# A change to a kernel

A Trainium2 kernel in Tile. Each change is traced through the code before it is run; then its result is given, and at the end why.

## The inputs

From the reference program:

~~~python
kernel_name = 'mk_seq_preln_d2_jaxref_r8_b7c2e4'
~~~

The reference program's inputs, by name, type and shape:

~~~text
L0_attn_x: float32 [8, 1024, 128]
L0_attn_Wq: float32 [256, 128]
L0_attn_Wkv_down: float32 [64, 128]
L0_attn_Wk_up: float32 [256, 64]
L0_attn_Wv_up: float32 [256, 64]
L0_attn_Wo: float32 [128, 256]
L0_ffn_gate_w: float32 [14, 128]
L0_ffn_w1: float32 [14, 128, 256]
L0_ffn_b1: float32 [14, 256]
L0_ffn_w2: float32 [14, 256, 128]
L0_ffn_b2: float32 [14, 128]
L1_attn_Wq: float32 [128, 128]
L1_attn_Wk: float32 [128, 128]
L1_attn_Wv: float32 [128, 128]
L1_attn_Wo: float32 [128, 128]
L1_ffn_router_w: float32 [8, 128]
L1_ffn_W1: float32 [8, 128, 512]
L1_ffn_b1: float32 [8, 512]
L1_ffn_W2: float32 [8, 512, 128]
L1_ffn_b2: float32 [8, 128]
~~~

## The kernel

This version passes the check below. Parts that the changes do not touch are left out, as marked.

~~~python
from contextlib import ExitStack
import concourse.bass as bass
import concourse.tile as tile
from concourse import mybir
# ... lines 5 to 10 stand in the diff
PSUM = bass.MemoryType.PSUM
P = 128
NB = 8
T = 1024
D = 128
CPB = T // P
NCHUNK = NB * CPB
LN_EPS = 1e-5
HD0 = 32
SCALE0 = HD0 ** -0.5
# ... lines 21 to 26 stand in the diff
E1, F1 = 8, 512
K1 = F1 // P
CAP1 = 1280
STEPS1 = 29
NOT_AN_EXPERT = 1000.0
BLK = 512
# ... lines 33 to 44 stand in the diff
    keep = ctx.enter_context(tc.tile_pool(name="keep", bufs=1))
    stat = ctx.enter_context(tc.tile_pool(name="stat", bufs=2))
    xs = []
    for b in range(NB):
        xb = keep.tile([P, CPB, D], F32, name=f"x{b}", tag=f"x{b}")
        xs.append(xb)
    nc.sync.dma_start(out=xs[0], in_=x[0].rearrange("(c p) d -> p c d", p=P))
    cst = keep.tile([P, C_END], F32, name="cst")
    nc.scalar.dma_start(out=cst, in_=consts)
    ident = cst[:, C_ID:C_ID + P]
    causal = cst[:, C_CAUS:C_CAUS + P]
    below = cst[:, C_LOW:C_LOW + P]
    blockdiag = cst[:, C_BD:C_BD + H1 * VW]
    headmask = cst[:, C_HM:C_HM + 4]
    scanmask = cst[:, C_SCAN:C_SCAN + NCHUNK]
    ones = keep.tile([P, P], F32, name="ones")
# ... lines 61 to 67 stand in the diff
        st = stat.tile([P, CPB, 6], F32, name="bnst")
        for c in range(CPB):
            nc.vector.bn_stats(st[:, c, :], xs[b][:, c, :])
            nc.vector.bn_aggr(mvs[b][:, c, :], st[:, c, :])
        ve = stat.tile([P, CPB], F32, name="ve")
        nc.vector.tensor_scalar(ve, mvs[b][:, :, 1], LN_EPS, None, ALU.add)
        nc.gpsimd.tensor_tensor(rstds[b], ve, mhalf, ALU.pow)
    def ln_apply(dst, b, c):
        nc.vector.tensor_scalar(
            dst, xs[b][:, c, :], mvs[b][:, c, 0:1], rstds[b][:, c:c + 1], ALU.subtract, ALU.mult
        )
    def ln_pieces(b, work, psum, ptag):
        xn = []
        def first():
            ln_stats(b)
            xn.append(work.tile([P, CPB, D], F32, name="xn"))
        def half(h):
            tp = psum.tile([P, CPK, P], F32, name="tp", tag=ptag)
            for i in range(CPK):
                c = h * CPK + i
                ln_apply(xn[0][:, c, :], b, c)
                nc.tensor.transpose(tp[:, i, :], xn[0][:, c, :], ident)
            nc.vector.tensor_copy(xT[b][:, h * BLK:(h + 1) * BLK], tp.rearrange("p c t -> p (c t)"))
        return [first, lambda: half(0), lambda: half(1)]
    def probabilities(b, w_sb, ne, psum, ptag):
        lg = psum.tile([P, CPB, ne], F32, name="lg", tag=ptag)
        for c in range(CPB):
            nc.tensor.matmul(
                lg[:, c, :], lhsT=xT[b][:, c * P:(c + 1) * P], rhs=w_sb, start=True, stop=True
            )
        shape = [P, CPB, ne]
        mx = stat.tile([P, CPB], F32, name="mx")
        nc.vector.tensor_reduce(mx, lg, AX.X, ALU.max)
        pr = stat.tile(shape, F32, name="pr", tag=f"pr{ne}")
        nc.vector.tensor_tensor(pr, lg, mx.unsqueeze(2).to_broadcast(shape), ALU.subtract)
        nc.scalar.activation(pr, pr, AF.Exp)
        sm = stat.tile([P, CPB], F32, name="sm")
        nc.vector.tensor_reduce(sm, pr, AX.X, ALU.add)
# ... lines 106 to 112 stand in the diff
        cand = stat.tile(shape, F32, name="cand", tag=f"cand{ne}")
        nc.vector.tensor_tensor(cand, pr, pm.unsqueeze(2).to_broadcast(shape), ALU.is_equal)
# ... lines 115 to 130 stand in the diff
        wkd_sb = wts.tile([P, R0], F32, name="wkd_sb")
        nc.scalar.dma_start(out=wkd_sb, in_=wkd)
        wku_sb = wts.tile([R0, 2 * P], F32, name="wku_sb")
        nc.scalar.dma_start(out=wku_sb, in_=wku)
        wq_sb = wts.tile([P, 2 * P], F32, name="wq_sb")
        nc.scalar.dma_start(out=wq_sb, in_=wq)
        wvu_sb = wts.tile([R0, 8 * HD0], F32, name="wvu_sb")
        nc.scalar.dma_start(out=wvu_sb, in_=wvu)
        wo0_sb = wts.tile([P, 2, D], F32, name="wo0_sb")
        nc.scalar.dma_start(out=wo0_sb, in_=wo0.rearrange("(g p) d -> p g d", p=P))
        gate_sb = wts.tile([P, E0], F32, name="gate_sb")
        nc.scalar.dma_start(out=gate_sb, in_=gate)
        ones_h = wts.tile([P, P], BF16, name="ones_h")
# ... lines 144 to 157 stand in the diff
                        xn[0][:, c, :], xs[b][:, c, :], mvs[b][:, c, 0:1], rstds[b][:, c:c + 1],
                        ALU.subtract, ALU.mult,
                    )
            def half(h):
                tp = bank((P, CPK, P), "tp")
                for i in range(CPK):
                    nc.tensor.transpose(tp[:, i, :], xn[0][:, h * CPK + i, :], ident)
                nc.scalar.copy(xT[b][:, h * BLK:(h + 1) * BLK], tp.rearrange("p c t -> p (c t)"))
            return [first, lambda: half(0), lambda: half(1)]
        def prep_batch(b):
            kvls[b] = kvl = work.tile([R0, T], F32, name="kvl")
            vs[b] = v = work.tile([P, CPB, 8 * HD0], F32, name="v")
            outs[b] = work.tile([P, 2, T], F32, name="outT")
            def latent(h):
                ps = bank(name="lat")
                cols = slice(h * BLK, (h + 1) * BLK)
                nc.tensor.matmul(ps[:R0, :], lhsT=wkd_sb, rhs=xT[b][:, cols], start=True, stop=True)
                nc.scalar.copy(kvl[:, cols], ps[:R0, :])
            def values(c2):
                ps = bank((P, 2, 8 * HD0), "val")
                for i in range(2):
                    c = 2 * c2 + i
                    nc.tensor.matmul(
                        ps[:, i, :], lhsT=kvl[:, c * P:(c + 1) * P], rhs=wvu_sb, start=True, stop=True
# ... lines 182 to 188 stand in the diff
        def prep_group(n):
# ... lines 190 to 205 stand in the diff
                r = slice(32 * h, 32 * h + 32)
                ps = bank(name="big")
                nc.tensor.matmul(
                    ps, lhsT=qTs[n][r, qc * P:(qc + 1) * P], rhs=kTs[n][r, kb * BLK:(kb + 1) * BLK],
                    start=True, stop=True,
# ... lines 211 to 222 stand in the diff
            nc.vector.tensor_tensor(parts[2], rest, parts[1], ALU.subtract)
            for i in range(3):
                for h in range(4):
                    row = 32 * h + i
                    nc.sync.dma_start(
                        out=nbs[n][row:row + 1, qb * BLK:(qb + 1) * BLK].rearrange("o (c t) -> o c t", c=CPK),
                        in_=parts[i][CPK * h:CPK * (h + 1), :],
                    )
        def scores(n, qb, kc, hp, e):
            cols = slice(qb * BLK, (qb + 1) * BLK)
            for h in (2 * hp, 2 * hp + 1):
                r = slice(32 * h, 32 * h + 32)
                r3 = slice(32 * h, 32 * h + 3)
                st = bank(name="st")
                nc.tensor.matmul(st, lhsT=ones_h[r3, :], rhs=nbs[n][r3, cols], start=True, stop=False)
                nc.tensor.matmul(
                    st, lhsT=kTs[n][r, kc * P:(kc + 1) * P], rhs=qTs[n][r, cols], start=False, stop=True
# ... lines 240 to 242 left out
        def weigh(n, qb, kc, e, den):
            b, g = divmod(n, 2)
            key = (n, qb, den)
            if kc == 0:
                vds[key] = pvd.tile([P, BLK], F32, name="den" if den else "num")
            for h in range(4):
                c0 = (4 * g + h) * HD0
                nc.tensor.matmul(
                    vds[key][32 * h:32 * h + 32, :],
                    lhsT=ones[:, :HD0] if den else vs[b][:, kc, c0:c0 + HD0], rhs=e[:, h, :],
                    start=kc == 0, stop=kc == CPB - 1,
                )
            if kc == CPB - 1:
                s = work.tile([P, BLK], F32, name="dens" if den else "nums")
                nc.scalar.copy(s, vds.pop(key))
                if den:
                    top = tops.pop()
                    def divide(i):
                        cols = slice(i * 64, (i + 1) * 64)
                        nc.vector.reciprocal(s[:, cols], s[:, cols])
                        nc.gpsimd.tensor_tensor(
                            outs[b][:, g, qb * BLK + i * 64:qb * BLK + (i + 1) * 64], top[:, cols], s[:, cols],
                            ALU.mult,
                        )
                    return [lambda i=i: divide(i) for i in range(BLK // 64)]
                tops.append(s)
            return []
        def finish_batch(b):
            def project(h):
                ps = bank((P, CPK, D), "op")
                for i in range(CPK):
                    c = h * CPK + i
                    for g in range(2):
                        nc.tensor.matmul(
                            ps[:, i, :], lhsT=outs[b][:, g, c * P:(c + 1) * P], rhs=wo0_sb[:, g, :],
                            start=g == 0, stop=g == 1,
# ... lines 279 to 302 stand in the diff
            qc, kb, hp = u // 4, (u // 2) % 2, u % 2
            largest(n, qc, kb, 1 - hp)
        for piece in prep_batch(0) + prep_group(0):
            piece()
        more = prep_group(1)
        for u in range(len(HALF)):
            smax_step(0, u)
            if u % 16 == 15:
# ... lines 311 to 314 left out
        for n in range(NG):
            b, g = divmod(n, 2)
            pieces = []
            if g == 0 and b + 1 < NB:
# ... lines 319 to 323 left out
            if n + 2 < NG:
                pieces.append(None)
            done, queue = 0, []
            for p in pieces:
                queue += prep_group(n + 2) if p is None else list(p)
            for u, (qb, kc, hp) in enumerate(HALF):
                if hp == 0:
                    e = work.tile([P, 4, BLK], F32, name="e", bufs=3)
# ... lines 332 to 336 left out
                if weighing is not None:
                    dividing += weigh(*weighing, den=hp == 1)
                if dividing:
                    dividing.pop(0)()
                if hp == 1:
                    weighing = (n, qb, kc, e)
                upto = (u + 1) * len(queue) // len(HALF)
                for piece in queue[done:upto]:
                    piece()
                done = upto
        weigh(*weighing, den=False)
        for piece in weigh(*weighing, den=True):
            piece()
# ... lines 350 to 424 stand in the diff
    w1_sb, w2_sb = [], []
    for e in range(E1):
        t = late.tile([P, F1], F32, name=f"W1_{e}", tag=f"W1_{e}")
        nc.sync.dma_start(out=t, in_=w1b[e])
        w1_sb.append(t)
        t = late.tile([P, K1, D], F32, name=f"W2_{e}", tag=f"W2_{e}")
        nc.sync.dma_start(out=t, in_=w2b[e].rearrange("(k p) d -> p k d", p=P))
        w2_sb.append(t)
    b1_sb = late.tile([P, E1, K1], F32, name="B1_sb")
    nc.scalar.dma_start(out=b1_sb, in_=b1b)
    b2_sb = late.tile([E1, D], F32, name="B2_sb")
    nc.scalar.dma_start(out=b2_sb, in_=b2b)
    b2_0 = late.tile([P, D], F32, name="B2_0")
    nc.scalar.dma_start(out=b2_0, in_=b2b[0:1, :].to_broadcast([P, D]))
    with ExitStack() as ph:
        wts = ph.enter_context(tc.tile_pool(name="c_w", bufs=1))
        work = ph.enter_context(tc.tile_pool(name="c_work", bufs=2))
        pa = ph.enter_context(tc.tile_pool(name="c_pa", bufs=4, space=PSUM))
        po = ph.enter_context(tc.tile_pool(name="c_po", bufs=2, space=PSUM))
        pm = ph.enter_context(tc.tile_pool(name="c_pm", bufs=2, space=PSUM))
        wq_sb = wts.tile([P, D], F32, name="wq1_sb")
        nc.scalar.dma_start(out=wq_sb, in_=wq1)
        wkv_sb = wts.tile([P, 2 * D], F32, name="wkv1_sb")
        nc.scalar.dma_start(out=wkv_sb, in_=wkv1)
        wo_sb = wts.tile([P, D], F32, name="wo1_sb")
        nc.scalar.dma_start(out=wo_sb, in_=wo1)
        router_sb = wts.tile([P, E1], F32, name="router_sb")
        nc.scalar.dma_start(out=router_sb, in_=router)
        def linear_attention(b):
            for piece in ln_pieces(b, work, pm, "pm"):
                piece()
            qT = work.tile([P, T], F32, name="qT1")
            kT = work.tile([P, T], F32, name="kT1")
            for h in range(2):
                cols = slice(h * BLK, (h + 1) * BLK)
                for dst, w in ((qT, wq_sb), (kT, wkv_sb[:, :D])):
                    ps = pm.tile([P, BLK], F32, name="ps", tag="pm")
                    nc.tensor.matmul(ps, lhsT=w, rhs=xT[b][:, cols], start=True, stop=True)
                    nc.vector.tensor_scalar(dst[:, cols], ps, 0.0, FEPS, ALU.max, ALU.add)
            qm = work.tile([P, 4, T], F32, name="qm", bufs=1)
            for j in range(4):
                nc.vector.tensor_scalar(qm[:, j, :], qT, headmask[:, j:j + 1], None, ALU.mult)
            state = work.tile([P, H1 * VW], F32, name="state", bufs=3)
            nc.gpsimd.memset(state, 0.0)
            for h in range(2):
                att = work.tile([P, CPK, D], F32, name="att")
                for i in range(CPK):
                    c = h * CPK + i
                    cols = slice(c * P, (c + 1) * P)
                    ps = pm.tile([P, 2 * D], F32, name="ps", tag="pm")
                    nc.tensor.matmul(ps, lhsT=xT[b][:, cols], rhs=wkv_sb, start=True, stop=True)
                    kk = work.tile([P, D], F32, name="kk")
                    nc.vector.tensor_scalar(kk, ps[:, :D], 0.0, FEPS, ALU.max, ALU.add)
                    va = work.tile([P, H1, VW], F32, name="va")
                    nc.gpsimd.memset(va[:, :, HD1:VW], 1.0)
                    nc.scalar.copy(
                        va[:, :, :HD1], ps[:, D:].rearrange("p (h m) -> p h m", h=H1)
                    )
                    am = work.tile([P, H1, P], F32, name="am")
                    for g in range(4):
                        r = slice(32 * g, 32 * g + 32)
                        a = pa.tile([P, 4, P], F32, name="a")
                        nc.tensor.matmul(a, lhsT=kT[r, cols], rhs=qm[r, :, cols], start=True, stop=True)
                        nc.vector.tensor_tensor(
                            am[:, 4 * g:4 * g + 4, :], a,
                            causal.unsqueeze(1).to_broadcast([P, 4, P]), ALU.mult,
                        )
                    o = po.tile([P, H1, VW], F32, name="o")
                    nc.tensor.matmul(
                        o.rearrange("p h m -> p (h m)"), lhsT=qT[:, cols], rhs=state,
# ... lines 495 to 501 left out
                    if c < CPB - 1:
                        ps = pm.tile([P, H1 * VW], F32, name="ps", tag="pm")
# ... lines 504 to 506 left out
                        add = work.tile([P, H1 * VW], F32, name="add")
                        nc.vector.tensor_tensor(add, ps, blockdiag, ALU.mult)
                        after = work.tile([P, H1 * VW], F32, name="state", bufs=3)
                        nc.gpsimd.tensor_tensor(after, state, add, ALU.add)
                        state = after
                    z = work.tile([P, H1], F32, name="z")
                    nc.vector.tensor_scalar(z, o[:, :, HD1], FEPS, None, ALU.add)
                    nc.vector.reciprocal(z, z)
                    nc.vector.tensor_tensor(
                        att[:, i, :].rearrange("p (h m) -> p h m", h=H1), o[:, :, :HD1],
                        z.unsqueeze(2).to_broadcast([P, H1, HD1]), ALU.mult,
                    )
# ... lines 519 to 525 stand in the diff
                    nc.tensor.matmul(py[:, i, :], lhsT=attT[:, i, :], rhs=wo_sb, start=True, stop=True)
                xv = xs[b][:, h * CPK:(h + 1) * CPK, :]
                nc.vector.tensor_tensor(xv, py, xv, ALU.add)
        def route(b):
            for piece in ln_pieces(b, work, pm, "pm"):
                piece()
            pr = probabilities(b, router_sb, E1, pm, "pm")
            top = first_of_largest(pr, E1, cst[:, C_I8:C_I8 + E1], ohs[b])
            nc.vector.tensor_tensor(
# ... lines 535 to 541 stand in the diff
        route(NB - 1)
    with ExitStack() as ph:
        res = ph.enter_context(tc.tile_pool(name="d_res", bufs=1))
        work = ph.enter_context(tc.tile_pool(name="d_work", bufs=2))
        ph_ps = ph.enter_context(tc.tile_pool(name="d_ph", bufs=4, space=PSUM))
        py_ps = ph.enter_context(tc.tile_pool(name="d_py", bufs=2, space=PSUM))
        pc_ps = ph.enter_context(tc.tile_pool(name="d_pc", bufs=2, space=PSUM))
        ys = [res.tile([P, CPK, D], F32, name=f"y{i}", tag=f"y{i}") for i in range(NBLK)]
        y0s = [res.tile([P, CPK, D], F32, name=f"y0{i}", tag=f"y0{i}") for i in range(NBLK)]
        def hidden1(blk, e):
            b, h = divmod(blk, 2)
            g = work.tile([P, K1, BLK], F32, name="h")
            for k in range(K1):
                ps = ph_ps.tile([P, BLK], F32, name="ph")
                nc.tensor.matmul(
                    ps, lhsT=w1_sb[e][:, k * P:(k + 1) * P],
                    rhs=xT[b][:, h * BLK:(h + 1) * BLK], start=True, stop=True,
                )
                if k % 2:
                    nc.vector.tensor_scalar(g[:, k, :], ps, b1_sb[:, e, k:k + 1], 0.0, ALU.add, ALU.max)
                else:
                    nc.scalar.activation(g[:, k, :], ps, AF.Relu, bias=b1_sb[:, e, k:k + 1])
            return g
        def output1(blk, e, g):
            b, h = divmod(blk, 2)
            y = ys[blk]
            if e == 0:
# ... lines 569 to 575 stand in the diff
                    nc.tensor.matmul(pb[:, i, :], lhsT=ohT[:, i, :], rhs=b2_sb, start=True, stop=True)
                nc.scalar.copy(y, pb)
            py = py_ps.tile([P, CPK, D], F32, name="py")
            for i in range(CPK):
                for k in range(K1):
                    nc.tensor.matmul(
                        py[:, i, :], lhsT=g[:, k, i * P:(i + 1) * P], rhs=w2_sb[e][:, k, :],
                        start=k == 0, stop=k == K1 - 1,
                    )
            if e == 0:
                nc.vector.tensor_tensor(
                    y0s[blk], py, b2_0.unsqueeze(1).to_broadcast([P, CPK, D]), ALU.add
                )
            for i in range(CPK):
                nc.vector.scalar_tensor_tensor(
                    y[:, i, :], py[:, i, :], ohs[b][:, h * CPK + i, e:e + 1], y[:, i, :],
                    ALU.mult, ALU.add,
                )
        full = [P, E1, NCHUNK]
        thr = res.tile([P, E1], F32, name="thr")
        nc.vector.memset(thr, 0.0)
        cmp = res.tile(full, F32, name="cmp")
        def wide(t):
            return t.unsqueeze(2).to_broadcast(full)
        def count(t):
            n = work.tile([P, E1], F32, name="n")
            nc.vector.tensor_reduce(n, t, AX.X, ALU.add)
            ps = pc_ps.tile([P, E1], F32, name="pc", tag="pc")
            nc.tensor.matmul(ps, lhsT=ones, rhs=n, start=True, stop=True)
            return ps
        def narrow(i):
            bit = 0.5 ** i
            cand = work.tile([P, E1], F32, name="candidate")
            nc.vector.tensor_scalar(cand, thr, bit, None, ALU.add)
            nc.vector.tensor_tensor(cmp, pv, wide(cand), ALU.is_ge)
            n = count(cmp)
            up = work.tile([P, E1], F32, name="up")
            nc.vector.tensor_scalar(up, n, float(CAP1), bit, ALU.is_ge, ALU.mult)
            nc.vector.tensor_tensor(thr, thr, up, ALU.add)
        kept = res.tile([P, NCHUNK], F32, name="kept")
        drop = res.tile([P, NCHUNK], F32, name="drop")
        def decide():
# ... lines 618 to 621 left out
            at = res.tile(full, F32, name="at")
            nc.vector.tensor_tensor(at, pv, wide(thr), ALU.is_equal)
            flat = "p e c -> p (e c)"
            before = pc_ps.tile(full, F32, name="pc", tag="pc")
            nc.tensor.matmul(before.rearrange(flat), lhsT=below, rhs=at.rearrange(flat), start=True, stop=True)
            total = pc_ps.tile(full, F32, name="pc", tag="pc")
# ... lines 628 to 638 left out
            nc.vector.tensor_scalar(cmp, pv, 0.0, None, ALU.is_gt)
            nc.vector.tensor_tensor(above, above, cmp, ALU.mult)
            nc.vector.tensor_reduce(kept, above.rearrange("p e c -> p c e"), AX.X, ALU.add)
            nc.vector.tensor_scalar(drop, kept, -1.0, 1.0, ALU.mult, ALU.add)
        last = None
        n = 0
        for blk in range(NBLK):
            for e in range(E1):
                g = hidden1(blk, e)
                if last is not None:
                    output1(*last)
                last = (blk, e, g)
# ... lines 651 to 656 left out
        output1(*last)
        for blk in range(NBLK):
            b, h = divmod(blk, 2)
            for i in range(CPK):
                c = h * CPK + i
                xv = xs[b][:, c, :]
                cc = b * CPB + c
                nc.vector.scalar_tensor_tensor(
                    xv, ys[blk][:, i, :], kept[:, cc:cc + 1], xv, ALU.mult, ALU.add
                )
                nc.vector.scalar_tensor_tensor(
                    xv, y0s[blk][:, i, :], drop[:, cc:cc + 1], xv, ALU.mult, ALU.add
                )
            nc.sync.dma_start(
                out=out[b, h * BLK:(h + 1) * BLK, :].rearrange("(c p) d -> p c d", p=P),
                in_=xs[b][:, h * CPK:(h + 1) * CPK, :],
            )
def _constants(np):
    c = np.zeros((P, C_END), np.float32)
    p = np.arange(P)
    c[:, C_ID:C_ID + P] = np.eye(P)
    c[:, C_CAUS:C_CAUS + P] = p[None, :] >= p[:, None]
    c[:, C_LOW:C_LOW + P] = p[:, None] < p[None, :]
    c[:, C_BD:C_BD + H1 * VW] = np.repeat(p[:, None] // HD1 == np.arange(H1)[None, :], VW, axis=1)
    c[:, C_HM:C_HM + 4] = (p[:, None] // HD1) % 4 == np.arange(4)[None, :]
# ... lines 682 to 687 stand in the diff
    import concourse.bacc as bacc
    from concourse.bass_utils import run_bass_kernel_spmd
    a = {k: np.asarray(v) for k, v in inputs.items()}
    given = {
        "x": a["L0_attn_x"],
        "wq": a["L0_attn_Wq"].T,
        "wkd": a["L0_attn_Wkv_down"].T,
        "wku": a["L0_attn_Wk_up"].T,
# ... lines 696 to 705 stand in the diff
        "router": a["L1_ffn_router_w"].T,
        "w1b": a["L1_ffn_W1"],
        "b1b": a["L1_ffn_b1"].reshape(E1, K1, P).transpose(2, 0, 1),
        "w2b": a["L1_ffn_W2"],
        "b2b": a["L1_ffn_b2"],
        "consts": _constants(np),
    }
    nc = bacc.Bacc("TRN2", target_bir_lowering=False, num_devices=1)
    arrays, args = {}, []
    for name, v in given.items():
        v = np.ascontiguousarray(v)
        arrays[f"in_{name}"] = v
        args.append(nc.dram_tensor(f"in_{name}", v.shape, mybir.dt.from_np(v.dtype), kind="ExternalInput").ap())
    args.append(nc.dram_tensor("out_x", (NB, T, D), F32, kind="ExternalOutput").ap())
# ... lines 720 to 723 left out
~~~

## The check

Each version is built for the chip and then run in the instruction-level simulator with its race detector on. The run must end, and the outputs must be finite and agree with the reference within bounds. A version can fail by a data race, a semaphore race, a deadlock, NaN or inf, wrong values, a read of memory that it has not written, or a refusal by the build. The simulator fills memory that was never written with NaN and refuses most reads of bytes that still belong to an earlier tile. Tile gives a tile its slot at its first write; tiles of one tag take their slots in the order in which the code first writes them, while other ready work may be reordered; a deadlock over slots is found when the kernel is built. The race detector takes semaphore waits and drains, with what follows from them, as order. Queue order serves between TensorE's matmuls and transposes, except in the row-tile case below; on another engine it does not order a compute instruction's write after an earlier compute instruction's read, whatever the distance. It also counts as data races, when nothing orders them, two engines on one PSUM bank and 32-partition quadrant, reads included; two matmuls from different row tiles of one tiling mode into one bank and quadrant; and two Pool instructions in which different Q7 cores both read or both write the same 16 partitions, the cores being counted from each operand's start partition. A wait on an engine's compute instruction covers its earlier compute instructions. Most reads of SBUF or PSUM bytes last written under another tensor's name are refused, padding included.

## Change 1, to the kernel above

~~~diff
--- before.py
+++ after.py
@@ -5,6 +5,7 @@
 from concourse._compat import with_exitstack
 F32 = mybir.dt.float32
 BF16 = mybir.dt.bfloat16
+U32 = mybir.dt.uint32
 AF = mybir.ActivationFunctionType
 ALU = mybir.AluOpType
 AX = mybir.AxisListType
@@ -21,6 +22,14 @@
 R0 = 64
 E0, F0 = 14, 256
 K0 = F0 // P
+CAP0 = NB * T
+TW0 = 256
+TI0 = TW0 // P
+NT0 = 2 * NB * T // TW0 + E0
+REG0 = TW0 + CAP0
+ROWS0 = E0 * REG0 + TW0
+B_W1, B_W2, B_B1, B_B2 = 0, F0, F0 + K0 * D, F0 + K0 * D + K0
+B_END = B_B2 + D
 H1, HD1 = 16, 8
 VW = HD1 + 1
 FEPS = 1e-6
@@ -33,12 +42,15 @@
 CPK = BLK // P
 NBLK = NB * T // BLK
 C_ID, C_CAUS, C_LOW, C_BD, C_HM, C_I14, C_I8, C_SCAN = 0, 128, 256, 384, 528, 532, 546, 554
-C_END = 618
+C_E0 = 618
+C_TW = C_E0 + E0 + 1
+C_J = C_TW + CAP0 // TW0
+C_END = C_J + NT0
 @with_exitstack
 def tile_two_layers(
     ctx: ExitStack,
     tc: tile.TileContext,
-    x, wq, wkd, wku, wvu, wo0, gate, w1a, b1a, w2a, b2a,
+    x, wq, wkd, wku, wvu, wo0, gate, blob0,
     wq1, wkv1, wo1, router, w1b, b1b, w2b, b2b, consts, out,
 ):
     nc = tc.nc
@@ -61,7 +73,7 @@
     nc.gpsimd.memset(ones, 1.0)
     mhalf = keep.tile([P, CPB], F32, name="mhalf")
     nc.gpsimd.memset(mhalf, -0.5)
-    xT = [keep.tile([P, T], F32, name=f"xT{b}", tag=f"xT{b}") for b in range(NB)]
+    xT = [None] * NB
     mvs = [keep.tile([P, CPB, 2], F32, name=f"mv{b}", tag=f"mv{b}") for b in range(NB)]
     rstds = [keep.tile([P, CPB], F32, name=f"rs{b}", tag=f"rs{b}") for b in range(NB)]
     def ln_stats(b):
@@ -106,7 +118,7 @@
         nc.vector.reciprocal(sm, sm)
         nc.vector.tensor_tensor(pr, pr, sm.unsqueeze(2).to_broadcast(shape), ALU.mult)
         return pr
-    def first_of_largest(pr, ne, indices, oh):
+    def first_of_largest(pr, ne, indices, oh, fi=None):
         shape = [P, CPB, ne]
         pm = stat.tile([P, CPB], F32, name="pm")
         nc.vector.tensor_reduce(pm, pr, AX.X, ALU.max)
@@ -115,16 +127,28 @@
         nc.vector.scalar_tensor_tensor(
             cand, cand, -NOT_AN_EXPERT, indices.unsqueeze(1).to_broadcast(shape), ALU.mult, ALU.add
         )
-        fi = stat.tile([P, CPB], F32, name="fi")
+        if fi is None:
+            fi = stat.tile([P, CPB], F32, name="fi")
         nc.vector.tensor_reduce(fi, cand, AX.X, ALU.min)
         nc.vector.tensor_tensor(oh, cand, fi.unsqueeze(2).to_broadcast(shape), ALU.is_equal)
         return pm
     layer0 = ctx.enter_context(ExitStack())
-    walls = layer0.enter_context(tc.tile_pool(name="walls", bufs=1))
-    wall = [walls.tile([P, CPB, E0], F32, name=f"wall{b}", tag=f"wall{b}") for b in range(NB)]
+    routes = layer0.enter_context(tc.tile_pool(name="routes", bufs=1))
+    dram = ctx.enter_context(tc.tile_pool(name="dram", bufs=1, space=bass.MemoryType.DRAM))
+    rows_in = dram.tile([ROWS0, D], F32, name="rows_in")
+    rows_out = dram.tile([NT0 * TW0, D], F32, name="rows_out")
+    chosen = routes.tile([P, 2, NB, CPB], F32, name="chosen")
+    shares = routes.tile([P, 2, NB, CPB], F32, name="shares")
+    ranks = routes.tile([P, 2, NB, CPB], F32, name="ranks")
+    counts = routes.tile([P, E0], F32, name="counts")
+    nc.gpsimd.memset(counts, 0.0)
+    found = routes.tile([P, NB, 2, CPB], U32, name="found")
+    layer0w = ctx.enter_context(ExitStack())
+    blob = layer0w.enter_context(tc.tile_pool(name="blob", bufs=1)).tile([P, E0, B_END], F32, name="blob")
     with ExitStack() as ph:
         wts = ph.enter_context(tc.tile_pool(name="a_w", bufs=1))
         work = ph.enter_context(tc.tile_pool(name="a_work", bufs=2))
+        stat0 = ph.enter_context(tc.tile_pool(name="a_stat", bufs=2))
         sc = ph.enter_context(tc.tile_pool(name="a_sc", bufs=6, space=PSUM))
         pvd = ph.enter_context(tc.tile_pool(name="a_pvd", bufs=1, space=PSUM))
         ph.enter_context(tc.manual_schedule(engines={mybir.EngineType.PE}))
@@ -144,14 +168,26 @@
         nc.gpsimd.memset(ones_h, 1.0)
         for b in range(1, NB):
             nc.sync.dma_start(out=xs[b], in_=x[b].rearrange("(c p) d -> p c d", p=P))
+        nc.sync.dma_start(out=blob, in_=blob0)
+        nil = work.tile([P, TI0 * D], F32, name="nil", tag="nums")
+        nc.gpsimd.memset(nil, 0.0)
+        nc.gpsimd.dma_start(
+            out=rows_in[:E0 * REG0, :].rearrange("(e r) d -> e r d", e=E0)[:, :TW0, :].rearrange(
+                "e (p i) d -> p e (i d)", i=TI0
+            ),
+            in_=nil.unsqueeze(1).to_broadcast([P, E0, TI0 * D]),
+        )
+        nc.gpsimd.dma_start(
+            out=rows_in[E0 * REG0:, :].rearrange("(p i) d -> p (i d)", i=TI0), in_=nil
+        )
         kvls, vs, outs = {}, {}, {}
         qTs, kTs, nmps, nbs = {}, {}, {}, {}
         def bank(shape=(P, BLK), name="sc"):
             return sc.tile(list(shape), F32, name=name, tag="sc")
-        def ln_pieces0(b):
-            xn = []
+        def ln_pieces0(b, xn):
             def first():
                 ln_stats(b)
+                xT[b] = work.tile([P, T], F32, name="xT")
                 xn.append(work.tile([P, CPB, D], F32, name="xn"))
                 for c in range(CPB):
                     nc.gpsimd.tensor_scalar(
@@ -182,7 +218,7 @@
                     )
                 nc.scalar.copy(v[:, 2 * c2:2 * c2 + 2, :], ps)
             return (
-                ln_pieces0(b)
+                ln_pieces0(b, [])
                 + [lambda h=h: latent(h) for h in range(2)]
                 + [lambda c2=c2: values(c2) for c2 in range(CPB // 2)]
             )
@@ -190,16 +226,16 @@
             b, g = divmod(n, 2)
             qTs[n] = qT = work.tile([P, T], F32, name="qT", bufs=3)
             kTs[n] = kT = work.tile([P, T], F32, name="kT", bufs=3)
-            nmps[n] = stat.tile([P, 4, CPB, 2], F32, name="nmp")
+            nmps[n] = stat0.tile([P, 4, CPB, 2], F32, name="nmp")
             nbs[n] = work.tile([P, T], BF16, name="nb")
             def project(dst, w, src, h):
                 cols = slice(h * BLK, (h + 1) * BLK)
                 ps = bank(name="prj")
-                nc.tensor.matmul(ps, lhsT=w[:, g * P:(g + 1) * P], rhs=src[:, cols], start=True, stop=True)
+                nc.tensor.matmul(ps, lhsT=w[:, g * P:(g + 1) * P], rhs=src[b][:, cols], start=True, stop=True)
                 nc.scalar.copy(dst[:, cols], ps)
             return [
                 lambda dst=dst, w=w, src=src, h=h: project(dst, w, src, h)
-                for h in range(2) for dst, w, src in ((qT, wq_sb, xT[b]), (kT, wku_sb, kvls[b]))
+                for h in range(2) for dst, w, src in ((qT, wq_sb, xT), (kT, wku_sb, kvls))
             ]
         def largest(n, qc, kb, hp):
             for h in (2 * hp, 2 * hp + 1):
@@ -211,12 +247,12 @@
                 )
                 nc.vector.tensor_reduce(nmps[n][:, h, qc, kb:kb + 1], ps, AX.X, ALU.max, negate=True)
         def spread(n, qb):
-            nm = stat.tile([P, 4, CPK], F32, name="nm")
+            nm = stat0.tile([P, 4, CPK], F32, name="nm")
             nc.vector.tensor_reduce(nm, nmps[n][:, :, qb * CPK:(qb + 1) * CPK, :], AX.X, ALU.min)
             ps = bank(name="nmt")
             nc.tensor.transpose(ps[:4 * CPK, :P], nm.rearrange("p h c -> p (h c)"), ident)
-            parts = [stat.tile([4 * CPK, P], BF16, name=f"part{i}") for i in range(3)]
-            rest = stat.tile([4 * CPK, P], F32, name="rest_m")
+            parts = [stat0.tile([4 * CPK, P], BF16, name=f"part{i}") for i in range(3)]
+            rest = stat0.tile([4 * CPK, P], F32, name="rest_m")
             nc.vector.tensor_copy(parts[0], ps[:4 * CPK, :P])
             nc.vector.tensor_tensor(rest, ps[:4 * CPK, :P], parts[0], ALU.subtract)
             nc.vector.tensor_copy(parts[1], rest)
@@ -279,24 +315,60 @@
                         )
                 xv = xs[b][:, h * CPK:(h + 1) * CPK, :]
                 nc.vector.tensor_tensor(xv, ps, xv, ALU.add)
+            xn, picked = [], []
             def weights():
                 pr = probabilities(b, gate_sb, E0, sc, "sc")
                 shape = [P, CPB, E0]
                 i14 = cst[:, C_I14:C_I14 + E0]
-                oh1 = stat.tile(shape, F32, name="oh1")
-                oh2 = stat.tile(shape, F32, name="oh2")
-                p1 = first_of_largest(pr, E0, i14, oh1)
-                rest = stat.tile(shape, F32, name="rest")
+                oh1 = stat0.tile(shape, F32, name="oh1")
+                oh2 = stat0.tile(shape, F32, name="oh2", bufs=1)
+                picked.extend((oh1, oh2))
+                p1 = first_of_largest(pr, E0, i14, oh1, chosen[:, 0, b, :])
+                rest = stat0.tile(shape, F32, name="rest", bufs=1)
                 nc.vector.scalar_tensor_tensor(rest, oh1, -2.0, pr, ALU.mult, ALU.add)
-                p2 = first_of_largest(rest, E0, i14, oh2)
-                s = stat.tile([P, CPB], F32, name="s12")
+                p2 = first_of_largest(rest, E0, i14, oh2, chosen[:, 1, b, :])
+                s = stat0.tile([P, CPB], F32, name="s12")
                 nc.vector.tensor_tensor(s, p1, p2, ALU.add)
                 nc.vector.tensor_scalar(s, s, 1e-10, None, ALU.max)
                 nc.vector.reciprocal(s, s)
-                nc.vector.tensor_tensor(oh1, oh1, oh2, ALU.add)
-                nc.vector.tensor_tensor(oh1, oh1, pr, ALU.mult)
-                nc.vector.tensor_tensor(wall[b], oh1, s.unsqueeze(2).to_broadcast(shape), ALU.mult)
-            return [lambda: project(0), lambda: project(1)] + ln_pieces0(b) + [weights]
+                for k, p in enumerate((p1, p2)):
+                    nc.vector.tensor_tensor(shares[:, k, b, :], p, s, ALU.mult)
+            def places():
+                shape = [P, CPB, E0]
+                flat = "p c e -> p (c e)"
+                both = stat0.tile(shape, F32, name="rest", bufs=1)
+                nc.vector.tensor_tensor(both, picked[0], picked[1], ALU.add)
+                ahead = stat0.tile(shape, F32, name="ahead", bufs=1)
+                nc.vector.tensor_copy(ahead[:, 0, :], counts)
+                for c in range(CPB - 1):
+                    nc.vector.tensor_tensor(ahead[:, c + 1, :], ahead[:, c, :], both[:, c, :], ALU.add)
+                nc.vector.tensor_tensor(counts, ahead[:, CPB - 1, :], both[:, CPB - 1, :], ALU.add)
+                ps = bank(shape, "rk")
+                nc.tensor.matmul(
+                    ps.rearrange(flat), lhsT=below, rhs=both.rearrange(flat), start=True, stop=False
+                )
+                nc.tensor.matmul(
+                    ps.rearrange(flat), lhsT=ones, rhs=ahead.rearrange(flat), start=False, stop=True
+                )
+                at = stat0.tile([P, 2, CPB], U32, name="at")
+                for k in range(2):
+                    pick = stat0.tile(shape, F32, name="cand", tag=f"cand{E0}")
+                    nc.vector.tensor_tensor(pick, ps, picked[k], ALU.mult)
+                    nc.vector.tensor_reduce(ranks[:, k, b, :], pick, AX.X, ALU.add)
+                    to = stat0.tile([P, CPB], F32, name="to")
+                    nc.vector.scalar_tensor_tensor(
+                        to, chosen[:, k, b, :], float(REG0), ranks[:, k, b, :], ALU.mult, ALU.add
+                    )
+                    nc.vector.tensor_scalar(at[:, k, :], to, float(TW0), None, ALU.add)
+                for c in range(CPB):
+                    for k in range(2):
+                        ins = nc.gpsimd.indirect_dma_start(
+                            out=rows_in, out_offset=bass.IndirectOffsetOnAxis(ap=at[:, k, c:c + 1], axis=0),
+                            in_=xn[0][:, c, :], in_offset=None,
+                        )
+                        tc.declare_no_dep(ins.ins, group="rows_in", reason="rows are distinct")
+                        tc.add_to_no_dep_group("rows_in", ins.ins)
+            return [lambda: project(0), lambda: project(1)] + ln_pieces0(b, xn) + [weights, places]
         NG = 2 * NB
         HALF = [(qb, kc, hp) for qb in range(2) for kc in range(CPB) for hp in range(2)]
         def smax_step(n, u):
@@ -350,75 +422,139 @@
         for piece in finish_batch(NB - 1):
             piece()
     with ExitStack() as ph:
-        wts = ph.enter_context(tc.tile_pool(name="b_w", bufs=1))
+        tab = ph.enter_context(tc.tile_pool(name="b_tab", bufs=1))
         work = ph.enter_context(tc.tile_pool(name="b_work", bufs=2))
-        ph_ps = ph.enter_context(tc.tile_pool(name="b_ph", bufs=2, space=PSUM))
-        py_ps = ph.enter_context(tc.tile_pool(name="b_py", bufs=3, space=PSUM))
-        b1_sb = wts.tile([P, E0, K0], F32, name="b1_sb")
-        nc.scalar.dma_start(out=b1_sb, in_=b1a)
-        b2_sb = wts.tile([E0, D], F32, name="b2_sb")
-        nc.scalar.dma_start(out=b2_sb, in_=b2a)
-        w1_sb, w2_sb = [], []
-        for e in range(E0):
-            t = wts.tile([P, F0], F32, name=f"w1_{e}", tag=f"w1_{e}")
-            nc.sync.dma_start(out=t, in_=w1a[e])
-            w1_sb.append(t)
-            t = wts.tile([P, K0, D], F32, name=f"w2_{e}", tag=f"w2_{e}")
-            nc.sync.dma_start(out=t, in_=w2a[e].rearrange("(k p) d -> p k d", p=P))
-            w2_sb.append(t)
-        accs = {}
-        def hidden0(blk, e):
-            b, h = divmod(blk, 2)
-            g = work.tile([P, K0, BLK], F32, name="g", bufs=3)
-            ps = ph_ps.tile([P, K0, BLK], F32, name="ph")
+        px = ph.enter_context(tc.tile_pool(name="b_px", bufs=2, space=PSUM))
+        ph_ps = ph.enter_context(tc.tile_pool(name="b_ph", bufs=3, space=PSUM))
+        py_ps = ph.enter_context(tc.tile_pool(name="b_py", bufs=2, space=PSUM))
+        pc = ph.enter_context(tc.tile_pool(name="b_pc", bufs=1, space=PSUM))
+        tot = pc.tile([P, E0], F32, name="tot")
+        nc.tensor.matmul(tot, lhsT=ones, rhs=counts, start=True, stop=True)
+        per = CAP0 // TW0
+        grid = tab.tile([P, E0, per], F32, name="grid")
+        nc.vector.tensor_tensor(
+            grid, tot.unsqueeze(2).to_broadcast([P, E0, per]),
+            cst[:, C_TW:C_TW + per].unsqueeze(1).to_broadcast([P, E0, per]), ALU.is_gt,
+        )
+        tiles = tab.tile([P, E0], F32, name="tiles")
+        nc.vector.tensor_reduce(tiles, grid, AX.X, ALU.add)
+        base = tab.tile([P, E0], F32, name="base")
+        upto = tab.tile([P, E0], F32, name="upto")
+        nc.vector.tensor_tensor_scan(upto, ones[:, :E0], tiles, 0.0, ALU.mult, ALU.add)
+        jshape = [1, NT0, E0]
+        past = tab.tile(jshape, F32, name="past")
+        nc.vector.tensor_tensor(
+            past, upto[0:1].unsqueeze(1).to_broadcast(jshape),
+            cst[0:1, C_J:C_J + NT0].unsqueeze(2).to_broadcast(jshape), ALU.is_le,
+        )
+        ej = tab.tile([1, NT0], F32, name="ej")
+        nc.vector.tensor_reduce(ej, past, AX.X, ALU.add)
+        nc.vector.tensor_scalar(ej, ej, float(E0 - 1), None, ALU.min)
+        exp_j = tab.tile([1, NT0], mybir.dt.int32, name="exp_j")
+        nc.vector.tensor_copy(exp_j, ej)
+        lead = tab.tile([P, E0 + 1], F32, name="lead")
+        nc.vector.scalar_tensor_tensor(base, upto, float(-TW0), tot, ALU.mult, ALU.add)
+        nc.vector.tensor_copy(lead[:, E0:], cst[:, C_E0 + E0:C_E0 + E0 + 1])
+        nc.vector.tensor_tensor(lead[:, :E0], base, cst[:, C_E0:C_E0 + E0], ALU.add)
+        hop = tab.tile([P, E0], F32, name="hop")
+        nc.vector.tensor_tensor(hop, lead[:, 1:], lead[:, :E0], ALU.subtract)
+        nc.vector.tensor_tensor(past, past, hop[0:1].unsqueeze(1).to_broadcast(jshape), ALU.mult)
+        rj = tab.tile([1, NT0], F32, name="rj")
+        nc.vector.tensor_reduce(rj, past, AX.X, ALU.add)
+        nc.vector.scalar_tensor_tensor(rj, cst[0:1, C_J:C_J + NT0], float(TW0), rj, ALU.mult, ALU.add)
+        nc.vector.tensor_scalar(rj, rj, lead[0:1, 0:1], float(E0 * REG0), ALU.add, ALU.min)
+        row_j = tab.tile([1, NT0], mybir.dt.int32, name="row_j")
+        nc.vector.tensor_copy(row_j, rj)
+        def fetch(j):
+            r = nc.sync.value_load(row_j[0:1, j:j + 1], min_val=0, max_val=ROWS0 - TW0)
+            t = work.tile([P, TI0, D], F32, name="xr", bufs=6)
+            nc.sync.dma_start(
+                out=t, in_=rows_in[bass.ds(r, TW0), :].rearrange("(p i) d -> p i d", i=TI0)
+            )
+            return t
+        def stage(j):
+            e = nc.vector.value_load(exp_j[0:1, j:j + 1], min_val=0, max_val=E0 - 1)
+            t = work.tile([P, 1, B_END], F32, name="wt", bufs=3)
+            nc.vector.tensor_copy(t, blob[:, bass.ds(e, 1), :])
+            return t[:, 0, :]
+        def turn(t):
+            ps = px.tile([P, TI0, P], F32, name="px")
+            for i in range(TI0):
+                nc.tensor.transpose(ps[:, i, :], t[:, i, :], ident)
+            xt = work.tile([P, TW0], F32, name="xt", bufs=3)
+            nc.vector.tensor_copy(xt, ps.rearrange("p i t -> p (i t)"))
+            return xt
+        def hidden0(w, xt):
+            g = work.tile([P, K0, TW0], F32, name="g", bufs=3)
+            ps = ph_ps.tile([P, K0, TW0], F32, name="ph")
             for k in range(K0):
                 nc.tensor.matmul(
-                    ps[:, k, :], lhsT=w1_sb[e][:, k * P:(k + 1) * P],
-                    rhs=xT[b][:, h * BLK:(h + 1) * BLK], start=True, stop=True,
-                )
-                nc.scalar.activation(g[:, k, :], ps[:, k, :], AF.Gelu, bias=b1_sb[:, e, k:k + 1])
+                    ps[:, k, :], lhsT=w[:, B_W1 + k * P:B_W1 + (k + 1) * P], rhs=xt, start=True, stop=True
+                )
+                nc.scalar.activation(g[:, k, :], ps[:, k, :], AF.Gelu, bias=w[:, B_B1 + k:B_B1 + k + 1])
             return g
-        def output0(blk, e, g):
-            b, h = divmod(blk, 2)
-            if e == 0:
-                acc = work.tile([P, CPK, D], F32, name="acc")
-                accs[blk] = acc
-                tp = py_ps.tile([P, CPK, P], F32, name="py")
-                for i in range(CPK):
-                    ln_apply(acc[:, i, :], b, h * CPK + i)
-                    nc.tensor.transpose(tp[:E0, i, :], wall[b][:, h * CPK + i, :], ident)
-                wT = work.tile([E0, CPK, P], F32, name="wT")
-                nc.vector.tensor_copy(wT, tp[:E0])
-                pb = py_ps.tile([P, CPK, D], F32, name="py")
-                for i in range(CPK):
-                    nc.tensor.matmul(pb[:, i, :], lhsT=wT[:, i, :], rhs=b2_sb, start=True, stop=True)
-                nc.vector.tensor_tensor(acc, pb, acc, ALU.add)
-            acc = accs[blk]
-            py = py_ps.tile([P, CPK, D], F32, name="py")
-            for i in range(CPK):
+        def output0(j, w, g):
+            ps = py_ps.tile([P, TI0, D], F32, name="py")
+            for i in range(TI0):
                 for k in range(K0):
                     nc.tensor.matmul(
-                        py[:, i, :], lhsT=g[:, k, i * P:(i + 1) * P], rhs=w2_sb[e][:, k, :],
-                        start=k == 0, stop=k == K0 - 1,
+                        ps[:, i, :], lhsT=g[:, k, i * P:(i + 1) * P],
+                        rhs=w[:, B_W2 + k * D:B_W2 + (k + 1) * D], start=k == 0, stop=k == K0 - 1,
                     )
-            for i in range(CPK):
+            y = work.tile([P, TI0, D], F32, name="y", bufs=4)
+            nc.vector.tensor_tensor(
+                y, ps, w[:, B_B2:B_B2 + D].unsqueeze(1).to_broadcast([P, TI0, D]), ALU.add
+            )
+            nc.gpsimd.dma_start(
+                out=rows_out[j * TW0:(j + 1) * TW0, :].rearrange("(p i) d -> p i d", i=TI0), in_=y
+            )
+        with tc.manual_schedule(
+            engines={mybir.EngineType.PE, mybir.EngineType.DVE, mybir.EngineType.SP}
+        ):
+            made, ahead = [], [fetch(j) for j in range(4)]
+            ready = [(stage(0), turn(ahead.pop(0)))]
+            for j in range(NT0):
+                if j + 4 < NT0:
+                    ahead.append(fetch(j + 4))
+                if ahead:
+                    ready.append((stage(j + 1), turn(ahead.pop(0))))
+                w, xt = ready.pop(0)
+                made.append((j, w, hidden0(w, xt)))
+                if len(made) > 1:
+                    output0(*made.pop(0))
+            output0(*made.pop(0))
+        shape = [P, CPB, E0]
+        for b in range(NB):
+            for k in range(2):
+                pick = work.tile(shape, F32, name="pick")
+                nc.vector.tensor_tensor(
+                    pick, chosen[:, k, b, :].unsqueeze(2).to_broadcast(shape),
+                    cst[:, C_J:C_J + E0].unsqueeze(1).to_broadcast(shape), ALU.is_equal,
+                )
+                nc.vector.tensor_tensor(pick, pick, base.unsqueeze(1).to_broadcast(shape), ALU.mult)
+                to = work.tile([P, CPB], F32, name="to")
+                nc.vector.tensor_reduce(to, pick, AX.X, ALU.add)
+                nc.vector.tensor_tensor(found[:, b, k, :], ranks[:, k, b, :], to, ALU.subtract)
+    layer0w.close()
+    def combine(b, work):
+        got = work.tile([P, 2, CPB, D], F32, name="got")
+        for c in range(CPB):
+            for k in range(2):
+                nc.gpsimd.indirect_dma_start(
+                    out=got[:, k, c, :], out_offset=None, in_=rows_out,
+                    in_offset=bass.IndirectOffsetOnAxis(ap=found[:, b, k, c:c + 1], axis=0),
+                )
+        acc = work.tile([P, CPB, D], F32, name="acc", bufs=1)
+        for c in range(CPB):
+            ln_apply(acc[:, c, :], b, c)
+            for k in range(2):
                 nc.vector.scalar_tensor_tensor(
-                    acc[:, i, :], py[:, i, :], wall[b][:, h * CPK + i, e:e + 1], acc[:, i, :],
-                    ALU.mult, ALU.add,
-                )
-            if e == E0 - 1:
-                nc.vector.tensor_scalar(acc, acc, -100.0, 100.0, ALU.max, ALU.min)
-                xv = xs[b][:, h * CPK:(h + 1) * CPK, :]
-                nc.gpsimd.tensor_tensor(xv, xv, acc, ALU.add)
-        last = None
-        for blk in range(NBLK):
-            for e in range(E0):
-                g = hidden0(blk, e)
-                if last is not None:
-                    output0(*last)
-                last = (blk, e, g)
-        output0(*last)
-    layer0.close()
+                    acc[:, c, :], got[:, k, c, :], shares[:, k, b, c:c + 1], acc[:, c, :], ALU.mult, ALU.add
+                )
+        nc.vector.tensor_scalar(acc, acc, -100.0, 100.0, ALU.max, ALU.min)
+        nc.gpsimd.tensor_tensor(xs[b], xs[b], acc, ALU.add)
+    tokens = ctx.enter_context(tc.tile_pool(name="tokens", bufs=1))
+    xT = [tokens.tile([P, T], F32, name=f"xT{b}", tag=f"xT{b}") for b in range(NB)]
     ohs = [keep.tile([P, CPB, E1], F32, name=f"oh{b}", tag=f"oh{b}") for b in range(NB)]
     pv = keep.tile([P, E1, NCHUNK], F32, name="pv")
     late = ctx.enter_context(tc.tile_pool(name="late", bufs=1))
@@ -519,7 +655,7 @@
                 tp = pm.tile([P, CPK, P], F32, name="ps", tag="pm")
                 for i in range(CPK):
                     nc.tensor.transpose(tp[:, i, :], att[:, i, :], ident)
-                attT = work.tile([P, CPK, P], F32, name="attT")
+                attT = work.tile([P, CPK, P], F32, name="attT", bufs=1)
                 nc.scalar.copy(attT, tp)
                 py = pm.tile([P, CPK, D], F32, name="ps", tag="pm")
                 for i in range(CPK):
@@ -535,7 +671,10 @@
                 pv[:, :, b * CPB:(b + 1) * CPB].rearrange("p e c -> p c e"), ohs[b],
                 top.unsqueeze(2).to_broadcast([P, CPB, E1]), ALU.mult,
             )
+        combine(0, work)
         for b in range(NB):
+            if b + 1 < NB:
+                combine(b + 1, work)
             linear_attention(b)
             if b:
                 route(b - 1)
@@ -569,7 +708,7 @@
                 tp = py_ps.tile([P, CPK, P], F32, name="py")
                 for i in range(CPK):
                     nc.tensor.transpose(tp[:E1, i, :], ohs[b][:, h * CPK + i, :], ident)
-                ohT = work.tile([E1, CPK, P], F32, name="ohT")
+                ohT = work.tile([E1, CPK, P], F32, name="ohT", bufs=1)
                 nc.vector.tensor_copy(ohT, tp[:E1])
                 pb = py_ps.tile([P, CPK, D], F32, name="py")
                 for i in range(CPK):
@@ -682,6 +821,10 @@
     c[:, C_I14:C_I14 + E0] = np.arange(E0) + NOT_AN_EXPERT
     c[:, C_I8:C_I8 + E1] = np.arange(E1) + NOT_AN_EXPERT
     c[:, C_SCAN:C_SCAN + NCHUNK] = np.arange(NCHUNK) > 0
+    c[:, C_E0:C_E0 + E0] = np.arange(E0) * REG0 + TW0
+    c[:, C_E0 + E0] = E0 * REG0
+    c[:, C_TW:C_TW + CAP0 // TW0] = np.arange(CAP0 // TW0) * TW0
+    c[:, C_J:C_J + NT0] = np.arange(NT0)
     return c
 def kernel(**inputs):
     import numpy as np
@@ -696,10 +839,15 @@
         "wvu": a["L0_attn_Wv_up"].T,
         "wo0": a["L0_attn_Wo"].T,
         "gate": a["L0_ffn_gate_w"].T,
-        "w1a": a["L0_ffn_w1"],
-        "b1a": a["L0_ffn_b1"].reshape(E0, K0, P).transpose(2, 0, 1),
-        "w2a": a["L0_ffn_w2"],
-        "b2a": a["L0_ffn_b2"],
+        "blob0": np.concatenate(
+            [
+                a["L0_ffn_w1"].transpose(1, 0, 2),
+                a["L0_ffn_w2"].reshape(E0, K0, P, D).transpose(2, 0, 1, 3).reshape(P, E0, K0 * D),
+                a["L0_ffn_b1"].reshape(E0, K0, P).transpose(2, 0, 1),
+                np.broadcast_to(a["L0_ffn_b2"], (P, E0, D)),
+            ],
+            axis=2,
+        ),
         "wq1": a["L1_attn_Wq"].T,
         "wkv1": np.concatenate([a["L1_attn_Wk"].T, a["L1_attn_Wv"].T], axis=1),
         "wo1": a["L1_attn_Wo"].T,
~~~

### Trace

1. Hunks in order.
 - Constants: TW0=256, TI0=2, NT0=64+14=78, REG0=8448, ROWS0=118528, B_END=642; `cst` grows from 618 to 743 columns.
 - Arguments: `blob0` replaces w1a, b1a, w2a and b2a.
 - `xT` becomes a list of None, filled per batch from `work`.
 - `first_of_largest` takes an outer `fi`.
 - New `routes` tiles, two DRAM tiles and `blob`; `stat0` takes over phase A statistics.
 - `nil` zero-fills padding rows through the tag "nums".
 - `weights` writes `chosen` and `shares`; `places` ranks tokens and scatters `xn` to `rows_in`.
 - Phase B becomes a 78-tile loop with register-held rows and experts.
 - `combine` gathers `rows_out` in phase C; `attT` and `ohT` drop to one buffer.
 - The host fills the new constants and packs the blob.

2. Argument order and packing. The dict runs …gate, blob0, wq1…, which matches the signature. w1 [14,128,256] transposes to [128,14,256]. w2 becomes [128,14,256], b1 [128,14,2] and b2 [128,14,128], so the sum is 642. `B_W2 + k * D` begins at 256 and `B_B1` at 512, in the concatenation's order.

3. Constants. C_E0=618 takes 15 columns, C_TW=633 takes 32, C_J=665 takes 78, and the end is 743. Every column read is written.

4. Phase A space in bytes per partition, each tile rounded up to 32.
 - keep: xs 32768, cst 2976, ones 512, mhalf 32, mv 512, rs 256, oh 2048, pv 2048 = 41152.
 - stat: 1760 × 2 = 3520. routes: 2112. blob: 35968. a_w: 4672.
 - a_work: xT, xn and kvl 8192 each; v and outT 16384 each; qT and kT 12288 each; nb 4096; e 24576; dens and nums 8192 = 118784.
 - a_stat: 2624 × 2 + 1344 = 6592.
 The total is 212800. The Trainium skill's SBUF page gives about 208 KiB usable, which is 212992. It fits narrowly, and that includes `oh` and `pv`, which are only written later. Narrow, but under.

5. Other phases. C: 41152 + 3520 + 2112 + tokens 32768 + late 33920 + c_w 2080 + c_work 89152 = 204704. D loses 5952 of old `stat` tags and 2048 of `ohT`, and gains 2112 + 480, so it shrinks. B's PSUM is px 2 + ph 3 + py 2 + pc 1 = 8 banks exactly.

6. Is `xT` overwritten before its last reader? Two slots. prep(0) and prep(1) come first. prep_group(3), run during n=1, is the last reader of prep(1)'s tile, and prep(2) is queued only at n=2. A later `finish_batch` reassigns `xT[b]` after both groups of b were projected. `project` looks up `src[b]` when it runs, after `first()` made the tile, so None is never indexed. The queue's exact lines are left out, but prep and finish keep at most two live tiles. The later rebinding of `xT` does not disturb phase A, whose pieces have run by then.

7. Zero fill. `nil` [P,256] is memset and then broadcast to [128,14,256], matching `"e (p i) d -> p e (i d)"`. The tail is rows 118272 to 118527. `nil` shares "nums" (512 wide), and the next owner of its slot waits for its release.

8. Ranks. `ahead[:, 0]` is `counts`; the loop adds seven chunks, and `counts` takes the eighth. `below` sums p' < p in the chunk and `ones` sums earlier chunks over partitions, so each (token, expert) gets a distinct rank. Both matmuls share 448 bytes of one bank: start on the first, stop on the second. `pick` reads one PSUM input only. A token's two experts differ, because `rest` subtracts 2 at the first. `counts` is memset before batch 0.

9. `both` reuses tag "rest" with one slot. Its first write follows `first_of_largest(rest…)` in code order, the last reader of the old tile. `oh1` and `oh2` stay until `pick`; `oh2`'s next write is the next batch's `weights`, so the single slot frees.

10. Scatter rows: e*8448 + 256 + rank, at most 14*8448−1, all below 2^24, so exact. Can two scatters race? They are excused from ordering among themselves by `declare_no_dep(... group="rows_in")`, and step 8 shows the rows distinct. The group holds only scatters, so edges from the zero fill and to `fetch` are not declared away. `xn`'s rewrite by Pool is not in the group either.

11. Tile table. `tiles` = number of thresholds 0, 256, … below tot = ceil(tot/256); `upto` is its running sum. The maximum is (16384+14*255)/256 floored, 77, which fits 78. `lead[e]` = e*8448+256+tot−256*upto. `past*hop` telescopes to lead[ej]−lead[0]; adding 256j and lead[0] gives the tile's start. For expert 0 with tot=300: tiles 2, lead 44; tile 0 reads rows 44–299 and tile 1 reads 300–555. The data is rows 256–555 and rows 44–255 are zero padding, so nothing unwritten is read. With all 14 past, lead[14]=118272 plus 256j is capped at 118272, the tail of zeros. The register bound 0..118272 holds.

12. Output row = input row − lead[e] = rank − base, which `found` computes; base ≤ 0, so it is not negative. `rows_out` has all 78×256 rows written.

13. Loop slots. Before j=0: fetches 0–3, stage 0. j=0: stage 1, hidden 0. j=1: stage 2, hidden 1, output 0; `wt` 0, 1 and 2 are live, three slots. j=40: stage 41 takes 38's slot, whose last reader was output 38 at j=39, earlier in DVE and PE order. j=77: `ahead` is empty, hidden 77, output 76, then output 77. `xr` needs at most five of six. No cycle under the fixed PE, DVE and SP orders.

14. `hidden0` now puts both k in one bank: the k=1 matmul against ACT reading k=0. The Tile tracker serialises same-bank access by two engines, and k=1's start clears only bits, not data. In `output0` group i=0 closes before i=1 opens. Correct numbers either way.

15. Token order: `"(p i) d -> p i d"` is used at fetch and at store; the transposed column i*128+p returns to partition p, slot i. Consistent.

16. `combine(b)` reads `mvs[b]` and `rstds[b]` from the post-attention statistics before `linear_attention(b)` recomputes them. `got` has two slots; `acc` has one, reused after the Pool add. Bias inside the share gives the same sum as before.

17. Removed `layer0.close()`: `routes` stays for `found` and `shares`. `layer0w.close()` frees `blob` last-in first-out, before `tokens`.

18. Weighing: no certain fault appears. The riskiest access is the unordered scatter with its later register-addressed read, closed by distinct ranks and by padding under every tile's lead; next is the narrow margin in phase A. How the builder treats the no-dependency group is unseen. The forecast is a pass.

Verdict before the run: it passes the check (chance of passing: 75 in 100).

### Result

The version passed the check. It also gave the right result on a Trainium2 chip.

## Why change 1 passed

A near version produced NaN or inf:

~~~text
NonfiniteError: rows_in_97 has 512 nan elements, 1.5625%
~~~

From that version to this one (the hunks that bear on the fault; 5 others are left out):

~~~diff
--- before.py
+++ after.py
@@ -27,5 +27,6 @@
 TI0 = TW0 // P
 NT0 = 2 * NB * T // TW0 + E0
-ROWS0 = E0 * CAP0 + NT0 * TW0
+REG0 = TW0 + CAP0
+ROWS0 = E0 * REG0 + TW0
 B_W1, B_W2, B_B1, B_B2 = 0, F0, F0 + K0 * D, F0 + K0 * D + K0
 B_END = B_B2 + D
@@ -168,4 +170,15 @@
             nc.sync.dma_start(out=xs[b], in_=x[b].rearrange("(c p) d -> p c d", p=P))
         nc.sync.dma_start(out=blob, in_=blob0)
+        nil = work.tile([P, TI0 * D], F32, name="nil", tag="nums")
+        nc.gpsimd.memset(nil, 0.0)
+        nc.gpsimd.dma_start(
+            out=rows_in[:E0 * REG0, :].rearrange("(e r) d -> e r d", e=E0)[:, :TW0, :].rearrange(
+                "e (p i) d -> p e (i d)", i=TI0
+            ),
+            in_=nil.unsqueeze(1).to_broadcast([P, E0, TI0 * D]),
+        )
+        nc.gpsimd.dma_start(
+            out=rows_in[E0 * REG0:, :].rearrange("(p i) d -> p (i d)", i=TI0), in_=nil
+        )
         kvls, vs, outs = {}, {}, {}
         qTs, kTs, nmps, nbs = {}, {}, {}, {}
@@ -343,7 +356,9 @@
                     nc.vector.tensor_tensor(pick, ps, picked[k], ALU.mult)
                     nc.vector.tensor_reduce(ranks[:, k, b, :], pick, AX.X, ALU.add)
+                    to = stat0.tile([P, CPB], F32, name="to")
                     nc.vector.scalar_tensor_tensor(
-                        at[:, k, :], chosen[:, k, b, :], float(CAP0), ranks[:, k, b, :], ALU.mult, ALU.add
+                        to, chosen[:, k, b, :], float(REG0), ranks[:, k, b, :], ALU.mult, ALU.add
                     )
+                    nc.vector.tensor_scalar(at[:, k, :], to, float(TW0), None, ALU.add)
                 for c in range(CPB):
                     for k in range(2):
@@ -437,10 +453,15 @@
         exp_j = tab.tile([1, NT0], mybir.dt.int32, name="exp_j")
         nc.vector.tensor_copy(exp_j, ej)
-        hop = tab.tile([1, E0], F32, name="hop")
-        nc.vector.tensor_scalar(hop, tiles[0:1], float(-TW0), float(CAP0), ALU.mult, ALU.add)
-        nc.vector.tensor_tensor(past, past, hop.unsqueeze(1).to_broadcast(jshape), ALU.mult)
+        lead = tab.tile([P, E0 + 1], F32, name="lead")
+        nc.vector.scalar_tensor_tensor(base, upto, float(-TW0), tot, ALU.mult, ALU.add)
+        nc.vector.tensor_copy(lead[:, E0:], cst[:, C_E0 + E0:C_E0 + E0 + 1])
+        nc.vector.tensor_tensor(lead[:, :E0], base, cst[:, C_E0:C_E0 + E0], ALU.add)
+        hop = tab.tile([P, E0], F32, name="hop")
+        nc.vector.tensor_tensor(hop, lead[:, 1:], lead[:, :E0], ALU.subtract)
+        nc.vector.tensor_tensor(past, past, hop[0:1].unsqueeze(1).to_broadcast(jshape), ALU.mult)
         rj = tab.tile([1, NT0], F32, name="rj")
         nc.vector.tensor_reduce(rj, past, AX.X, ALU.add)
         nc.vector.scalar_tensor_tensor(rj, cst[0:1, C_J:C_J + NT0], float(TW0), rj, ALU.mult, ALU.add)
+        nc.vector.tensor_scalar(rj, rj, lead[0:1, 0:1], float(E0 * REG0), ALU.add, ALU.min)
         row_j = tab.tile([1, NT0], mybir.dt.int32, name="row_j")
         nc.vector.tensor_copy(row_j, rj)
~~~

The easiest place to break is the last tile of each expert. The loop always fetches `TW0` = 256 rows, while an expert's count is rarely a multiple of 256, so some fetched rows hold no token.

In the near version `hop` was `CAP0` minus 256 per tile. Each window therefore began at a multiple of 256 inside the expert's region, and the last window ran past the final rank into rows that no scatter had written. The message fits: 512 NaN elements at 1.5625 % means 32768 elements in all, one 256 × 128 window, and 512 / 128 = 4 unwritten rows. Likely that expert's count was 4 short of a multiple of 256; the message does not name the expert.

Here `at` adds `float(TW0)`, so tokens start 256 rows into the region. `lead` makes an expert's last window end at its last token, and the slack falls at the front. The `nil` DMAs zero those 256 rows for all 14 experts and the last 256 rows. The `ALU.min` with `float(E0 * REG0)` sends unused tiles to that zeroed tail.

The deciding rule is the check's: memory never written holds NaN. What the near version does on a chip is not run.

The trace in hindsight. Step 11 decided it: with a count of 300 the windows are 44–299 and 300–555, the data is 256–555, and rows 44–255 are zeros from the fill in step 7. The sums recount: 212800 bytes in phase A, 204704 in phase C, at most 77 used tiles of 78. Step 6's queue order partly rested on left-out lines, and step 18 left open how the builder treats the no-dependency group. The pass settles for the check that the narrow margin in phase A builds and that the group drops no needed order. The chip gave the right result in its own run.

To carry over. When dense work becomes fixed-size tiles over variable-length groups, run one group whose count is not a multiple of the tile and find who wrote every row of its partial tile and of the unused tiles.
